# A change to a kernel

A Trainium2 kernel in raw Bass. Each change is traced through the code before it is run; then its result is given, and at the end why.

## The inputs

From the reference program:

~~~python
kernel_name = 'mk_macaron_d1_jaxref_r8_b58ce0'
_drawn_inputs = setup_inputs
def setup_inputs(seed: int=0):
    np.random.seed(seed)
    _w = jnp.asarray
    def _L0_attn_setup():
        import jax, jax.numpy as jnp
        import numpy as np
        D_MODEL, N_HEADS, N_KV, HEAD_DIM, D_LAT = (128, 8, 2, 128, 32)
        N_REP = N_HEADS // N_KV
        B, T = (2, 256)
        key = jax.random.key(seed)
        ks = jax.random.split(key, 8)
        s = lambda fan_in: 1.0 / np.sqrt(fan_in)
        return {'x': jax.random.normal(ks[0], (B, T, D_MODEL), jnp.float32), 'wq': jax.random.normal(ks[1], (D_MODEL, N_HEADS * HEAD_DIM), jnp.float32) * s(D_MODEL), 'wk_down': jax.random.normal(ks[2], (D_MODEL, N_KV * D_LAT), jnp.float32) * s(D_MODEL), 'wv_down': jax.random.normal(ks[3], (D_MODEL, N_KV * D_LAT), jnp.float32) * s(D_MODEL), 'wk_up': jax.random.normal(ks[4], (D_LAT, HEAD_DIM), jnp.float32) * s(D_LAT), 'wv_up': jax.random.normal(ks[5], (D_LAT, HEAD_DIM), jnp.float32) * s(D_LAT), 'wo': jax.random.normal(ks[6], (N_HEADS * HEAD_DIM, D_MODEL), jnp.float32) * s(N_HEADS * HEAD_DIM)}
    _L0_attn_in = _L0_attn_setup()
    def _L0_ffn_setup():
        import jax, jax.numpy as jnp
        import numpy as np
        TOP_K = 2
        EPS = 1e-10
        key = jax.random.key(seed)
        k1, k2, k3, k4 = jax.random.split(key, 4)
        B, S, H, E = (4, 256, 128, 8)
        tokens = jax.random.normal(k1, (B, S, H), dtype=jnp.float32)
        router_w = jax.random.normal(k2, (E, H), dtype=jnp.float32) * (1.0 / np.sqrt(H))
        router_b = jax.random.normal(k3, (E,), dtype=jnp.float32) * 0.01
        expert_weights = jax.random.normal(k4, (E, H, H), dtype=jnp.float32) * (1.0 / np.sqrt(H))
        return {'tokens': tokens, 'router_w': router_w, 'router_b': router_b, 'expert_weights': expert_weights}
    _L0_ffn_in = _L0_ffn_setup()
    _d = {'L0_attn_x': _L0_attn_in['x'], 'L0_attn_wq': _L0_attn_in['wq'], 'L0_attn_wk_down': _L0_attn_in['wk_down'], 'L0_attn_wv_down': _L0_attn_in['wv_down'], 'L0_attn_wk_up': _L0_attn_in['wk_up'], 'L0_attn_wv_up': _L0_attn_in['wv_up'], 'L0_attn_wo': _L0_attn_in['wo'], 'L0_ffn_router_w': _L0_ffn_in['router_w'], 'L0_ffn_router_b': _L0_ffn_in['router_b'], 'L0_ffn_expert_weights': _L0_ffn_in['expert_weights']}
    _x0 = _d['L0_attn_x']
    _d['L0_attn_x'] = jax.random.normal(jax.random.fold_in(jax.random.key(seed), 1), (4, 1024, 128), dtype=_x0.dtype)
    del _x0
    return _d
def setup_inputs(seed=0):
    import zlib
    import numpy as np
    out = dict(_drawn_inputs(seed))
    spreads = {}
    factors = {}
    for name, (base, spread) in spreads.items():
        noise = np.random.default_rng([zlib.crc32(name.encode()), seed]).standard_normal(out[name].shape)
        drawn = base * np.exp(spread * noise) if base else spread * noise
        out[name] = jnp.asarray(drawn.astype(out[name].dtype))
    for name, factor in factors.items():
        out[name] = (out[name] * factor).astype(out[name].dtype)
    return out
~~~

## The kernel

This version passes the check below. Parts that the changes do not touch are left out, as marked.

~~~python
from contextlib import ExitStack
import concourse.bass as bass
from concourse import mybir
F32 = mybir.dt.float32
F32R = mybir.dt.float32r
BF16 = mybir.dt.bfloat16
FP16 = mybir.dt.float16
ALU = mybir.AluOpType
ACT = mybir.ActivationFunctionType
AX = mybir.AxisListType
NB, T, D = 4, 1024, 128
P = 128
NT = T // P
CH = 512
NC = T // CH
TC = CH // P
NE = 8
NH, NKV, DL = 8, 2, 32
NR = NH // NKV
NU = NH * NC
SCALE = float(D) ** -0.5
# ... lines 22 to 24 left out
MROW = 3 * DL
KROWS = MROW + 2
VCOLS = 3 * DL + 1
BLOCKS = [(c, j) for c in range(NC) for j in range(TC * (c + 1))]
MBLOCKS = [(i, k) for i in range(NT) for k in range(i // TC + 1)]
NBL = len(BLOCKS)
NS = NH * NBL
GS = NS // NKV
# ... lines 33 to 37 left out
NP = 8
NST = 2
MX, ST, OB, FB = 0, 2, 4, 5
NFB = 3
# ... lines 42 to 44 left out
LOAD = 4
FRONT = 8
BACK = FRONT + 34
STACK_1 = 3
VALUES_1 = STACK_1 + PV_LAG
POWER = 4
# ... lines 51 to 54 left out
LOGITS = 14
ROUTE = 16
PICK = 3
ROUTE_SLOTS = 4
Y_BACK = 73
# ... lines 60 to 66 stand in the diff
N_DMA = 16
JOBS = 2 * NT
CONST_STEPS = 9
def last_block(u):
    h, c = divmod(u, NC)
# ... lines 72 to 90 left out
for _m in range(NS):
    if _m % NBL == MAX_LEAD - NBL - ROW_LEAD:
        ENTRIES.append(("row", _m // NBL - 1))
    ENTRIES.append(("block", _m))
ENTRY = {e: n for n, e in enumerate(ENTRIES)}
assert len(ENTRIES) % 2 == 0
def at(k, s):
# ... lines 98 to 103 stand in the diff
def timeline(engine, slot, front, join, back):
    for s in range(CUT, CUT + NS):
        front(0, s)
    def run(k, lo, hi):
        for s in range(lo, hi):
# ... lines 109 to 116 left out
    run(0, -MAX_LEAD, CUT + NS)
    with engine.Fori(1, NB - 1) as k:
        run(k, CUT, CUT + NS)
    run(NB - 1, CUT, CUT + NS)
    for s in range(CUT, CUT + NS):
# ... lines 122 to 124 left out
def macaron(nc, x, wq, wk_down, wv_down, wk_up, wv_up, wo, router_w, router_b, experts, out):
    ctx = ExitStack()
    with ctx:
        def sb(name, shape, dt=F32):
            return ctx.enter_context(nc.sbuf_tensor(name, shape, dt))
        def sem(name):
            return ctx.enter_context(nc.semaphore(name))
        def sems(name, n):
            return [sem(f"{name}{i}") for i in range(n)]
        bank = [ctx.enter_context(nc.psum_tensor(f"bank{i}", [P, CH], F32)) for i in range(8)]
        ident = sb("ident", [P, P])
# ... lines 136 to 140 left out
        wq_sb = sb("wq_sb", [P, NH, D])
        wk_up_sb = sb("wk_up_sb", [DL, D])
        wv_up_sb = sb("wv_up_sb", [DL, D])
        wo_sb = sb("wo_sb", [P, NH, D])
        down_sb = sb("down_sb", [P, 2 * NKV * DL])
        rw_sb = sb("rw_sb", [NE, D])
        rb_sb = sb("rb_sb", [P, NE])
        we_sb = sb("we_sb", [P, NE * D])
        wqT = sb("wqT", [P, NH * D])
        upT = sb("upT", [P, 2 * DL])
        aq_hi = sb("aq_hi", [P, NH * DL], F32R)
        aq_lo = sb("aq_lo", [P, NH * DL], F32R)
        down_hi = sb("down_hi", [P, 2 * NKV * DL], F32R)
        down_lo = sb("down_lo", [P, 2 * NKV * DL], F32R)
        we_hi = sb("we_hi", [P, NE * D], F32R)
        we_lo = sb("we_lo", [P, NE * D], F32R)
        rw_hi = sb("rw_hi", [P, NE], F32R)
        rw_lo = sb("rw_lo", [P, NE], F32R)
        wo_lat = sb("wo_lat", [P, NKV, D])
        x0 = sb("x0", [P, NT, D])
        x1 = sb("x1", [P, NT, D])
        x1_kept = sb("x1_kept", [P, NT, D])
        x2 = sb("x2", [P, NT, D])
        x3 = sb("x3", [P, NT, D])
# ... lines 165 to 170 left out
        xn = sb("xn", [P, NT, D])
        xT_hi = sb("xT_hi", [P, 2, T], F32R)
        xT_lo = sb("xT_lo", [P, 2, T], F32R)
        g_l = sb("g_l", [P, NT, NE])
        g_s = sb("g_s", [P, NT, NE])
        g_e = sb("g_e", [P, NT, NE])
        g_k = sb("g_k", [P, NT, NE])
        g_1 = sb("g_1", [P, NT, NE])
# ... lines 179 to 186 stand in the diff
        k_hi = sb("k_hi", [NKV * DL, T], F32R)
        k_lo = sb("k_lo", [NKV * DL, T], F32R)
        q_stack = sb("q_stack", [KROWS, NH, T], F32R)
        k_stack = sb("k_stack", [KROWS, NKV, T], F32R)
        v_lat = sb("v_lat", [P, NT, NKV, DL])
        v_parts = sb("v_parts", [P, NT, NKV, VCOLS + 1], BF16)
        v_rest = sb("v_rest", [P, NT, DL])
        m_part = sb("m_part", [P, NH, 2, NT])
        m_fin = sb("m_fin", [P, NH, NT])
        mT = sb("mT", [NT, NH, P])
        mT_hi = sb("mT_hi", [NT, NH, P], F32R)
        mT_lo = sb("mT_lo", [NT, NH, P], F32R)
        prob = sb("prob", [P, NP, CH])
        prob_lo = sb("prob_lo", [P, NP, CH], FP16)
        o_sum = sb("o_sum", [P, 2, TC, DL])
# ... lines 202 to 208 stand in the diff
        prep_act = sem("prep_act")
        prep_dve = sem("prep_dve")
        x_loaded = sem("x_loaded")
        bn_done = sems("bn_done", 3)
        stat_step = sems("stat_step", 3)
        rstd_step = sems("rstd_step", 3)
        xn_ready = sems("xn_ready", 3)
        xT_psum = sems("xT_psum", 3)
        xhi_ready = sems("xhi_ready", 3)
        xlo_ready = sems("xlo_ready", 3)
        logits_done = sems("logits_done", 2)
# ... lines 220 to 227 stand in the diff
        kept = sem("kept")
        q_done = sem("q_done")
        k_done = sem("k_done")
        v_done = sem("v_done")
        qhi_ready = sem("qhi_ready")
        qlo_ready = sem("qlo_ready")
        khi_ready = sem("khi_ready")
        klo_ready = sem("klo_ready")
        v_ready = sem("v_ready")
        v_step = sems("v_step", NKV)
        stacked = sems("stacked", NH)
        mx_done = sem("mx_done")
        mx_red = sem("mx_red")
        m_merged = sem("m_merged")
        mT_psum = sem("mT_psum")
        mT_ready = sem("mT_ready")
        mlo_ready = sem("mlo_ready")
        m_row = sems("m_row", 2)
        st_done = sem("st_done")
        p_ready = sem("p_ready")
        split_done = {True: sem("split_pool"), False: sem("split_dve")}
        pv_done = sem("pv_done")
        norm_step = sem("norm_step")
        yT_psum = sem("yT_psum")
        yT_ready = sem("yT_ready")
        attn_done = sem("attn_done")
        x2_ready = sem("x2_ready")
        CREDIT = 1
        def per_expert(ap):
            return ap.unsqueeze(2).to_broadcast([P, NT, NE])
        def upper_half(s, w):
            return prob[:, s % NP, :].bitcast(BF16)[:, 1:2 * w:2]
        def cols(c):
            return slice(c * CH, (c + 1) * CH)
        def others_tiles(b, f):
            if f == 0:
                return (b - 2) * NT + CREDIT
            return min(b + 3, NB) * NT if isinstance(b, int) else (b + 3) * NT
# ... lines 266 to 286 stand in the diff
                    sp.dma_start(k_stack[n * DL:(n + 1) * DL, g, :].bitcast(F32),
                                 part[rows, :].bitcast(F32)).then_inc(stacked[g * NR], N_DMA)
                for r in range(NR):
                    rows = slice(r * DL, (r + 1) * DL)
                    for n, part in enumerate((q_hi, q_lo, q_hi)):
                        sp.dma_start(q_stack[n * DL:(n + 1) * DL, g * NR + r, :].bitcast(F32),
                                     part[rows, g, :].bitcast(F32)).then_inc(stacked[g * NR + r], N_DMA)
            def slot(k, s):
                b, ls = at(k, s + ROW_LEAD)
                if ls % NBL == 0 and real(b):
                    h = ls // NBL
                    sp.wait_ge(mlo_ready, b * NH + h + 1)
                    for n, part in enumerate((mT_hi, mT_lo)):
                        sp.dma_start(q_stack[MROW + n:MROW + n + 1, h, :].bitcast(F32),
                                     part[:, h, :].bitcast(F32)).then_inc(m_row[h % 2], N_DMA)
                b, ls = at(k, s)
                if real(b):
                    if ls == STACK_1:
                        stack(b, 1)
                    if ls == KEEP:
                        need(sp, x2_ready, b * NC)
# ... lines 308 to 318 stand in the diff
                pass
            def back(b, s):
                if s == BACK + Y[1] + job_slot(JOBS - 1) + PICK + 1:
                    tokens = out[bass.ds(b, 1)].rearrange("o (t p) d -> p (o t) d", p=P)
                    sp.wait_ge(tile_done[1], (b + 1) * NT + CREDIT)
                    sp.dma_start(tokens, x3[:])\
                        .then_inc(stored, N_DMA)
            timeline(sp, slot, front, join, back)
            sp.wait_ge(stored, NB * N_DMA + CREDIT)
        @block.gpsimd
        def _(pool):
            steps = [0]
            def step(ins):
                ins.then_inc(const_step, 1)
                steps[0] += 1
                pool.wait_ge(const_step, steps[0])
# ... lines 335 to 337 left out
            step(nc.gpsimd.memset(ident[:], 0.0))
            select(ident[:], 0, [[-1, P]], 1)
# ... lines 340 to 346 left out
            assert steps[0] == CONST_STEPS
            def norm_power(b, l):
# ... lines 349 to 351 left out
                nc.gpsimd.tensor_tensor(shift[:, l], neg_mean[:, l], rstd[:, l], ALU.mult).then_inc(rstd_step[l], 1)
            def finish_tile(b, f, t, dst):
                if t == 0:
                    if f == 1:
# ... lines 356 to 371 stand in the diff
                if j is not None and j % 2:
                    finish_tile(b, f, j // 2, dst)
            def slot(k, s):
                b, ls = at(k, s + ROW_LEAD)
                if ls % NBL == 0 and real(b):
                    h = ls // NBL
                    pool.wait_ge(mT_ready, b * 2 * NH + 2 * h + 2)
# ... lines 379 to 381 left out
                if real(b) and on_pool(ls):
                    w = CH - offset(ls)
                    pool.wait_ge(p_ready, b * NS + ls + 1)
                    nc.gpsimd.tensor_tensor(prob_lo[:, ls % NP, 0:w], prob[:, ls % NP, 0:w],
                                            upper_half(ls, w), ALU.subtract).then_inc(split_done[True], 1)
            def front(b, s):
                if s == FRONT + POWER:
                    norm_power(b, 0)
                if s == LN1 + POWER:
                    norm_power(b, 1)
                expert_piece(b, 0, s - FRONT - Y[0], x1)
            def join(b, s):
                pass
            def back(b, s):
                if s == BACK + POWER:
                    norm_power(b, 2)
                expert_piece(b, 1, s - BACK - Y[1], x3)
            timeline(pool, slot, front, join, back)
        @block.scalar
# ... lines 401 to 419 stand in the diff
                    if l == 0:
                        need(act, xT_psum[1], b * NC)
                    elif l == 1:
                        act.wait_ge(xT_psum[0], (b + 1) * NC)
                        need(act, xT_psum[2], (b - 1) * NC)
                    else:
                        act.wait_ge(xT_psum[0], min(b + 3, NB) * NC if isinstance(b, int) else (b + 3) * NC)
                        act.wait_ge(xT_psum[1], min(b + 2, NB) * NC if isinstance(b, int) else (b + 2) * NC)
                for t in range(2 * n, 2 * n + 2):
                    nc.scalar.activation(xn[:, t, :], src[:, t, :], ACT.Identity, bias=shift[:, l, t:t + 1],
                                         scale=rstd[:, l, t:t + 1]).then_inc(xn_ready[l], 1)
            def high_part(b, l, c):
                if c == 0:
                    if l == 0:
                        need(act, v_done, b)
# ... lines 435 to 439 left out
                copy(xT_hi[:, l // 2, cols(c)], bank[FB + c][:]).then_inc(xhi_ready[l], 1)
            def norm_piece(b, l, src, n):
                if 0 <= n - XN < NT // 2:
                    normalise(b, l, src, n - XN)
                if n in (XT, XT + XT_STEP):
# ... lines 445 to 451 stand in the diff
                    act.wait_ge(gate_step[f], (b + 1) * GATE_STEPS)
                    need(act, tile_done[1 - f], others_tiles(b, f))
                if t < 2:
                    need(act, tile_done[f], b * NT + f * CREDIT)
                else:
# ... lines 457 to 464 stand in the diff
                nc.scalar.activation(g_e[:], g_s[:], ACT.Exp).then_inc(gate_exp[f], 1)
            def slot(k, s):
                b, ls = at(k, s + ROW_LEAD)
                if ls % NBL == 0 and real(b):
                    h = ls // NBL
                    act.wait_ge(mT_psum, b * NH + h + 1)
                    src = bank[MX + ENTRY["row", h if h < NH - 1 else -1] % 2][0:NT, 0:P]
                    copy(mT[:, h, :], src).then_inc(mT_ready, 1)
                    copy(mT_hi[:, h, :], src).then_inc(mT_ready, 1)
                b, ls = at(k, s)
                if real(b):
                    w = CH - offset(ls)
                    act.wait_ge(st_done, b * NS + ls + 1)
                    need(act, pv_done, b * NS + ls - NP + 1)
                    nc.scalar.activation(prob[:, ls % NP, 0:w], bank[ST + ls % NST][:, 0:w], ACT.Exp,
                                         scale=SCALE).then_inc(p_ready, 1)
            def front(b, s):
# ... lines 482 to 487 stand in the diff
                    for h in range(NH):
                        need(act, stacked[h], b * N_DMA * (6 if h % NR == 0 else 3))
                    for c in range(NC):
                        act.wait_ge(k_done, b * NC + c + 1)
                        copy(k_hi[:, cols(c)], bank[FB + c][0:NKV * DL, :]).then_inc(khi_ready, 1)
                if 1 <= s - PROJ <= NKV * NC:
                    n = s - PROJ - 1
                    g, c = divmod(n, NC)
                    act.wait_ge(q_done, b * NKV * NC + n + 1)
                    copy(q_hi[:, g, cols(c)], bank[FB + (n + 2) % NFB][:]).then_inc(qhi_ready, 1)
                if s == PROJ + NKV * NC + 1:
                    act.wait_ge(v_done, b + 1)
                    need(act, v_step[1], b * 4)
                    copy(v_lat[:].rearrange("p t g l -> p (t g l)"), bank[FB][:]).then_inc(v_ready, 1)
            def join(b, s):
                n = s - JOIN
                if 0 <= n < NKV * NC:
                    g, c = divmod(n, NC)
                    act.wait_ge(yT_psum, b * NKV * NC + n + 1)
                    copy(yT[:, g, cols(c)], bank[FB + n % NFB][:]).then_inc(yT_ready, 1)
# ... lines 508 to 514 left out
        def _(dve):
            V = nc.vector
            for e in range(NE):
                V.memset(rank[:, e:e + 1], float(NE - e)).then_inc(set_up, 1)
            V.memset(m_part[:], -3e38).then_inc(set_up, 1)
            V.memset(v_parts[:, :, :, VCOLS - 1:VCOLS], 1.0).then_inc(set_up, 1)
            V.memset(k_stack[MROW:KROWS, :, :].bitcast(F32), -1.0).then_inc(set_up, 1)
            V.memset(g_r[:, 0, :], 0.0).then_inc(y_done[1], CREDIT)
            V.memset(g_r[:, 1, :], 0.0).then_inc(tile_done[1], CREDIT)
# ... lines 524 to 537 stand in the diff
            dve.wait_ge(stored, CREDIT)
            def halves(l, src, tiles):
                for t in tiles:
                    V.bn_stats(stats[:, l, t, :], src[:, t, :]).then_inc(bn_done[l], 1)
            def statistics(b, l, lo, hi):
# ... lines 543 to 550 left out
                step(0, V.tensor_tensor, neg_mean[:, l], mean_e, mean_o, ALU.add)
                step(1, V.tensor_tensor, diff[:, l], mean_e, mean_o, ALU.subtract)
                step(2, V.tensor_tensor, diff[:, l], diff[:, l], diff[:, l], ALU.mult)
                step(3, V.tensor_tensor, var_eps[:, l], sq_e, sq_o, ALU.add)
                step(4, V.tensor_scalar, diff[:, l], diff[:, l], 0.25, LN_EPS, ALU.mult, ALU.add)
                step(5, V.scalar_tensor_tensor, out=var_eps[:, l], in0=var_eps[:, l], scalar=1.0 / D, in1=diff[:, l],
                     op0=ALU.mult, op1=ALU.add)
                step(6, V.tensor_scalar, neg_mean[:, l], neg_mean[:, l], -0.5, None, ALU.mult)
            def low_part(b, l, c):
                dve.wait_ge(xhi_ready[l], b * NC + c + 1)
                low(xT_lo[:, l // 2, cols(c)], bank[FB + c][:], xT_hi[:, l // 2, cols(c)]).then_inc(xlo_ready[l], 1)
# ... lines 562 to 574 left out
            def routing(b, f, lo, hi):
# ... lines 576 to 602 left out
                step(16, V.scalar_tensor_tensor, out=r[4], in0=r[4], scalar=EPS, in1=r[5],
                     op0=ALU.mult, op1=ALU.add)
                step(17, V.reciprocal, r[4], r[4])
                step(18, V.tensor_tensor, r[5], r[5], r[4], ALU.mult)
                step(19, V.tensor_scalar, r[6], r[5], EPS, 2.0, ALU.max, ALU.mult)
                step(20, V.reciprocal, r[6], r[6])
                step(21, V.tensor_scalar, r[7], r[5], EPS, 1.0, ALU.mult, ALU.add)
                step(22, V.tensor_tensor, r[7], r[7], r[6], ALU.mult)
                step(23, V.tensor_tensor, r[7], r[7], r[4], ALU.mult)
                step(24, V.tensor_tensor, gate[:, f], g_l[:], per_expert(r[7]), ALU.mult)
            def combine(b, f, j, src):
                t = j // 2
                if t == 0:
                    dve.wait_ge(gate_step[f], (b + 1) * GATE_STEPS)
                    need(dve, tile_done[1 - f], others_tiles(b, f))
                if t < 2:
                    need(dve, tile_done[f], b * NT + f * CREDIT)
# ... lines 620 to 640 stand in the diff
                    dve.wait_ge(tile_done[0], b * NT + j // 2 + 1)
                    halves(1, dst, [j // 2])
            def slot(k, s):
                b, ls = at(k, s - NORM_LAG)
                if real(b) and ls in UNIT_ENDS:
                    u = UNIT_ENDS[ls]
                    h, c = divmod(u, NC)
                    dve.wait_ge(pv_done, b * NS + ls + 1)
                    o = bank[OB][:, 0:TC * VCOLS].rearrange("p (t v) -> p t v", t=TC)
                    V.reciprocal(rden[:, u % 2, :], o[:, :, 3 * DL]).then_inc(norm_step, 1)
                    V.tensor_reduce(out=o_sum[:, u % 2], in_=o[:, :, 0:3 * DL].rearrange("p t (n l) -> p t l n", n=3),
                                    op=ALU.add, axis=AX.X).then_inc(norm_step, 1)
                    dve.wait_ge(norm_step, b * 3 * NU + 3 * u + 2)
                    if u == 0:
                        need(dve, yT_psum, b * NKV * NC)
                    V.tensor_tensor(y_lat[:, c * TC:(c + 1) * TC, h, :], o_sum[:, u % 2],
                                    rden[:, u % 2, :].unsqueeze(2).to_broadcast([P, TC, DL]), ALU.mult)\
                        .then_inc(norm_step, 1)
                b, ls = at(k, s + MAX_LEAD - 1)
                if real(b) and ls % NBL == NBL - 1:
                    h = ls // NBL
                    dve.wait_ge(mx_red, b * NS + ls + 1)
# ... lines 663 to 665 left out
                if real(b):
                    h, (i, kc) = ls // NBL, MBLOCKS[ls % NBL]
                    w = min(CH, (i + 1) * P - kc * CH)
                    dve.wait_ge(mx_done, b * NS + ls + 1)
                    V.reduce_max(m_part[:, h, kc, i:i + 1], bank[MX + ENTRY["block", ls] % 2][:, 0:w], AX.X).then_inc(mx_red, 1)
                b, ls = at(k, s)
                if real(b) and not on_pool(ls):
                    w = CH - offset(ls)
                    dve.wait_ge(p_ready, b * NS + ls + 1)
# ... lines 675 to 678 left out
            def value_parts(b, g):
                part = [v_parts[:, :, g, n * DL:(n + 1) * DL] for n in range(3)]
                if g == 0:
                    dve.wait_ge(v_ready, b + 1)
                need(dve, pv_done, (b - 1) * NS + (g + 1) * GS)
# ... lines 684 to 689 left out
                V.tensor_tensor(part[2], v_rest[:], part[1], ALU.subtract).then_inc(v_step[g], 1)
            def route_slice(b, f, n):
                per = -(-GATE_STEPS // ROUTE_SLOTS)
                routing(b, f, n * per, min(GATE_STEPS, (n + 1) * per))
            def front(b, s):
# ... lines 695 to 702 stand in the diff
                    for c in range(NC):
                        dve.wait_ge(khi_ready, b * NC + c + 1)
                        low(k_lo[:, cols(c)], bank[FB + c][0:NKV * DL, :], k_hi[:, cols(c)]).then_inc(klo_ready, 1)
                if 2 <= s - PROJ <= NKV * NC + 1:
                    n = s - PROJ - 2
# ... lines 708 to 714 stand in the diff
                if 0 <= c < NC:
                    dve.wait_ge(attn_done, b * NC + c + 1)
                    if c == 0:
                        dve.wait_ge(kept, (b + 1) * N_DMA)
                    tiles = slice(c * TC, (c + 1) * TC)
                    V.tensor_tensor(x2[:, tiles, :], bank[FB + c + 1][:].rearrange("p (t d) -> p t d", t=TC),
                                    x1_kept[:, tiles, :], ALU.add).then_inc(x2_ready, 1)
# ... lines 722 to 724 left out
                norm_piece(b, 2, x2, s - BACK)
                if 0 <= s - BACK - ROUTE < ROUTE_SLOTS:
                    route_slice(b, 1, s - BACK - ROUTE)
                expert_piece(b, 1, s - BACK - Y[1], x2, x3)
            timeline(dve, slot, front, join, back)
# ... lines 730 to 757 stand in the diff
            def transposes(b, l, c):
                if l == 0 and c == 0:
                    need(pe, v_ready, b)
                    need(pe, qlo_ready, b * NKV * NC)
                    need(pe, x2_ready, (b - 1) * NC)
                if l == 1 and c == 0:
                    need(pe, gate_step[1], (b - 2) * GATE_STEPS + 1)
                if l == 2 and c == 0:
                    layer_read(0, min(b + 3, NB) if isinstance(b, int) else b + 3)
                    pe.wait_ge(x2_ready, (b + 1) * NC)
                pe.wait_ge(xn_ready[l], b * NT + (c + 1) * TC)
                for i in range(TC):
                    last = nc.tensor.transpose(bank[FB + c][:, i * P:(i + 1) * P], xn[:, c * TC + i, :], ident[:])
                last.then_inc(xT_psum[l], 1)
            def three(dst, lhs, rhs):
                mm(dst, lhs[0], rhs[0], start=True, stop=False)
                mm(dst, lhs[0], rhs[1], start=False, stop=False)
                return mm(dst, lhs[1], rhs[0], start=False, stop=True)
            def both(hi, lo, *at):
                return hi[at], lo[at]
            def x_part(f, t):
                return both(xT_hi, xT_lo, slice(None), f, slice(t * P, (t + 1) * P))
            def router(b, f, l):
                pe.wait_ge(xlo_ready[l], (b + 1) * NC)
                for t in range(NT):
                    last = three(bank[FB][:, t * NE:(t + 1) * NE], x_part(f, t), (rw_hi[:], rw_lo[:]))
                last.then_inc(logits_done[f], 1)
            def expert_products(b, f, j):
# ... lines 786 to 792 stand in the diff
                    if f == 1:
                        batches = min(b + 3, NB) if isinstance(b, int) else b + 3
                        pe.wait_ge(v_ready, batches)
                        pe.wait_ge(qlo_ready, batches * NKV * NC)
                three(bank[FB + j % NFB][:], x_part(f, t), both(we_hi, we_lo, slice(None), cols(half)))\
                    .then_inc(y_done[f], 1)
            def bank_of(b, entry):
# ... lines 800 to 802 left out
                if what == "block":
                    need(pe, mx_red, before * NS + i + 1)
                else:
                    need(pe, mT_ready, (before * NH + i + 1) * 2)
                return bank[MX + n % 2]
            def maximum(b, ls):
# ... lines 809 to 811 left out
                if ls % NBL == 0:
                    pe.wait_ge(stacked[h], (b + 1) * N_DMA * (6 if h % NR == 0 else 3))
                into = bank_of(b, ("block", ls))
                last = mm(into[:, 0:w], q_stack[0:MROW, h, i * P:(i + 1) * P],
                          k_stack[0:MROW, h // NR, kc * CH:kc * CH + w], start=True, stop=not diagonal)
                if diagonal:
                    last = mm(into[:, w - P:w], ident_b[:], mask_qk[:], start=False, stop=True)
                last.then_inc(mx_done, 1)
            def scores(b, ls):
                h, (c, j) = ls // NBL, BLOCKS[ls % NBL]
                off = offset(ls)
                if ls % NBL == 0:
                    pe.wait_ge(m_row[h % 2], (b * NH // 2 + h // 2 + 1) * 2 * N_DMA)
                need(pe, p_ready, b * NS + ls - NST + 1)
                last = mm(bank[ST + ls % NST][:, 0:CH - off], k_stack[:, h // NR, j * P:(j + 1) * P],
                          q_stack[:, h, c * CH + off:(c + 1) * CH], start=True, stop=not diagonal(ls))
                if diagonal(ls):
                    last = mm(bank[ST + ls % NST][:, 0:P], ident_b[:], mask_kq[:], start=False, stop=True)
                last.then_inc(st_done, 1)
            def values(b, ls):
# ... lines 832 to 835 left out
                if ls % GS == 0:
                    pe.wait_ge(v_step[ls // GS], (b + 1) * 4)
                mine = on_pool(ls)
                pe.wait_ge(split_done[mine], b * splits(NS - 1, mine) + splits(ls, mine))
                if first:
                    need(pe, norm_step, (b * NU + h * NC + c) * 3)
                v = v_parts[:, j, h // NR, 0:VCOLS]
                hi = upper_half(ls, w)
                for n, i in enumerate(range(off // P, TC)):
                    acc = bank[OB][:, i * VCOLS:(i + 1) * VCOLS]
                    mm(acc, hi[:, n * P:(n + 1) * P], v, start=first and i == 0, stop=False, skip_group_check=True)
                    last = mm(acc, prob_lo[:, ls % NP, n * P:(n + 1) * P], v, start=False,
                              stop=final and i == TC - 1, skip_group_check=True)
                last.then_inc(pv_done, 1)
            def slot(k, s):
                b, ls = at(k, s + ROW_LEAD)
                if ls % NBL == 0 and real(b):
                    h = ls // NBL
                    pe.wait_ge(m_merged, b * NH + h + 1)
                    if h < NH - 1:
                        into = bank_of(b, ("row", h))
                    elif isinstance(b, int) and b == NB - 1:
# ... lines 858 to 860 left out
                    nc.tensor.transpose(into[0:NT, 0:P], m_fin[:, h, :], ident[:]).then_inc(mT_psum, 1)
# ... lines 862 to 870 left out
                        values(b, ls)
            def norm_piece(b, l, n):
                if n in (XT, XT + XT_STEP):
                    transposes(b, l, (n - XT) // XT_STEP)
# ... lines 875 to 886 stand in the diff
                              both(xT_hi, xT_lo, slice(None), 0, cols(c))).then_inc(k_done, 1)
                if 1 <= s - PROJ <= NKV * NC:
                    n = s - PROJ - 1
                    g, c = divmod(n, NC)
                    if n in (1, 2):
                        pe.wait_ge(klo_ready, b * NC + n)
                    elif n == 3:
                        pe.wait_ge(qlo_ready, b * NKV * NC + 1)
                    three(bank[FB + (n + 2) % NFB][:], both(aq_hi, aq_lo, slice(None), slice(g * P, (g + 1) * P)),
                          both(xT_hi, xT_lo, slice(None), 0, cols(c))).then_inc(q_done, 1)
                if s == PROJ + NKV * NC + 1:
                    pe.wait_ge(qlo_ready, b * NKV * NC + 2)
                    for t in range(NT):
                        last = three(bank[FB][:, t * nk:(t + 1) * nk], x_part(0, t), (down_hi[:, nk:], down_lo[:, nk:]))
                    last.then_inc(v_done, 1)
            def join(b, s):
                n = s - JOIN
                if n == 0:
                    pe.wait_ge(norm_step, (b + 1) * NU * 3)
                    need(pe, tile_done[1], b * NT + CREDIT)
                    pe.wait_ge(v_ready, min(b + 2, NB) if isinstance(b, int) else b + 2)
                    pe.wait_ge(qlo_ready, (min(b + 2, NB) if isinstance(b, int) else b + 2) * NKV * NC)
                if 0 <= n < NKV * NC:
# ... lines 910 to 912 left out
                    for i in range(TC):
                        last = nc.tensor.transpose(bank[FB + n % NFB][:, i * P:(i + 1) * P],
                                                   y_lat[:, c * TC + i, g * NR:(g + 1) * NR, :]
                                                   .rearrange("p r l -> p (r l)"), ident[:])
                    last.then_inc(yT_psum, 1)
                if n == NKV * NC:
                    pe.wait_ge(yT_ready, (b + 1) * NKV * NC)
                    for c in range(NC):
                        for i in range(TC):
                            t = c * TC + i
                            for g in range(NKV):
                                last = mm(bank[FB + c + 1][:, i * D:(i + 1) * D], yT[:, g, t * P:(t + 1) * P],
                                          wo_lat[:, g, :], start=g == 0, stop=g == NKV - 1)
                        last.then_inc(attn_done, 1)
# ... lines 927 to 949 left out
~~~

## The check

Each version is built for the chip and then run in the instruction-level simulator with its race detector on. The run must end, and the outputs must be finite and agree with the reference within bounds. A version can fail by a data race, a semaphore race, a deadlock, NaN or inf, wrong values, a read of memory that it has not written, or a refusal by the build. The simulator fills memory that was never written with NaN and refuses most reads of bytes that still belong to an earlier tile.

## Change 1, to the kernel above

~~~diff
--- before.py
+++ after.py
@@ -60,7 +60,8 @@
 Y = [18, Y_BACK - BACK]
 LN1 = FRONT + Y[0] + 25
 PROJ = LN1 + XT + XT_STEP + 3
-STACK_0 = PROJ + 7
+STACK_0 = PROJ + 4
+VALUES_0 = PROJ + 7
 HALF = NE // 2
 STAT_STEPS = 7
 GATE_STEPS = 25
@@ -98,6 +99,8 @@
     return k + s // NS if s // NS else k, s % NS
 def real(b):
     return not isinstance(b, int) or 0 <= b < NB
+def is_first(b):
+    return isinstance(b, int) and b == 0
 def need(engine, semaphore, value):
     if not isinstance(value, int) or value > 0:
         engine.wait_ge(semaphore, value)
@@ -179,8 +182,8 @@
         g_2 = sb("g_2", [P, NT, NE])
         g_r = sb("g_r", [P, 8, NT])
         gate = sb("gate", [P, 2, NT, NE])
-        dve_sum = sb("dve_sum", [P, 2, 2, D])
-        scaled = sb("scaled", [P, 2, 2, 2, D])
+        scaled = sb("scaled", [P, 2, HALF, D])
+        dve_sum = sb("dve_sum", [P, 2, 3, D])
         pair_sum = sb("pair_sum", [P, 2, 2, D])
         q_hi = sb("q_hi", [P, NKV, T], F32R)
         q_lo = sb("q_lo", [P, NKV, T], F32R)
@@ -202,7 +205,11 @@
         rden = sb("rden", [P, 2, TC])
         y_lat = sb("y_lat", [P, NT, NH, DL])
         yT = sb("yT", [P, NKV, T])
-        w_loaded = sem("w_loaded")
+        small_loaded = sem("small_loaded")
+        we_loaded = sem("we_loaded")
+        rb_loaded = sem("rb_loaded")
+        wq_loaded = sem("wq_loaded")
+        wo_loaded = sem("wo_loaded")
         const_step = sem("const_step")
         set_up = sem("set_up")
         prep_pe = sem("prep_pe")
@@ -220,8 +227,8 @@
         gate_step = sems("gate_step", 2)
         gate_exp = sems("gate_exp", 2)
         y_done = sems("y_done", 2)
+        act_picked = sems("act_picked", 2)
         dve_picked = sems("dve_picked", 2)
-        act_picked = sems("act_picked", 2)
         pair_step = sems("pair_step", 2)
         tile_done = sems("tile_done", 2)
         stored = sem("stored")
@@ -266,21 +273,28 @@
         block = ctx.enter_context(nc.Block())
         @block.sync
         def _(sp):
-            sp.dma_start(wk_up_sb[:], wk_up).then_inc(w_loaded, N_DMA)
-            sp.dma_start(wv_up_sb[:], wv_up).then_inc(w_loaded, N_DMA)
-            sp.dma_start(rw_sb[:], router_w).then_inc(w_loaded, N_DMA)
-            sp.dma_start(rb_sb[:], router_b.unsqueeze(0).to_broadcast([P, NE])).then_inc(w_loaded, N_DMA)
-            sp.dma_start(wq_sb[:], wq.rearrange("m (h d) -> m h d", h=NH)).then_inc(w_loaded, N_DMA)
+            def load(b):
+                tokens = x[bass.ds(b, 1)].rearrange("o (t p) d -> p (o t) d", p=P)
+                need(sp, tile_done[0], b * NT)
+                sp.dma_start(x0[:], tokens).then_inc(x_loaded, N_DMA)
+            load(0)
+            sp.dma_start(rw_sb[:], router_w).then_inc(small_loaded, N_DMA)
+            sp.dma_start(wk_up_sb[:], wk_up).then_inc(small_loaded, N_DMA)
+            sp.dma_start(wv_up_sb[:], wv_up).then_inc(small_loaded, N_DMA)
+            sp.dma_start(down_sb[:, 0:NKV * DL], wk_down).then_inc(small_loaded, N_DMA)
+            sp.dma_start(down_sb[:, NKV * DL:], wv_down).then_inc(small_loaded, N_DMA)
             sp.dma_start(we_sb[:].rearrange("h (e d) -> h e d", e=NE),
-                         experts.rearrange("e h d -> h e d")).then_inc(w_loaded, N_DMA)
-            sp.dma_start(down_sb[:, 0:NKV * DL], wk_down).then_inc(w_loaded, N_DMA)
-            sp.dma_start(down_sb[:, NKV * DL:], wv_down).then_inc(w_loaded, N_DMA)
-            sp.dma_start(wo_sb[:], wo.rearrange("(h d) n -> d h n", h=NH)).then_inc(w_loaded, N_DMA)
+                         experts.rearrange("e h d -> h e d")).then_inc(we_loaded, N_DMA)
+            sp.dma_start(rb_sb[:], router_b.unsqueeze(0).to_broadcast([P, NE])).then_inc(rb_loaded, N_DMA)
+            sp.dma_start(wq_sb[:], wq.rearrange("m (h d) -> m h d", h=NH)).then_inc(wq_loaded, N_DMA)
+            sp.dma_start(wo_sb[:], wo.rearrange("(h d) n -> d h n", h=NH)).then_inc(wo_loaded, N_DMA)
             def stack(b, g):
                 need(sp, st_done, (b - 1) * NS + (g + 1) * GS)
                 need(sp, mx_done, (b - 1) * NS + (g + 1) * GS)
                 if g == 0:
                     sp.wait_ge(klo_ready, b * NC + NC)
+                    sp.wait_ge(qlo_ready, b * NKV * NC + NC)
+                else:
                     sp.wait_ge(qlo_ready, b * NKV * NC + NKV * NC)
                 rows = slice(g * DL, (g + 1) * DL)
                 for n, part in enumerate((k_hi, k_hi, k_lo)):
@@ -308,11 +322,8 @@
                         sp.wait_ge(tile_done[0], (b + 1) * NT)
                         sp.dma_start(x1_kept[:], x1[:]).then_inc(kept, N_DMA)
             def front(b, s):
-                if s == LOAD:
-                    tokens = x[bass.ds(b, 1)].rearrange("o (t p) d -> p (o t) d", p=P)
-                    need(sp, tile_done[0], b * NT)
-                    sp.dma_start(x0[:], tokens)\
-                        .then_inc(x_loaded, N_DMA)
+                if s == LOAD and not is_first(b):
+                    load(b)
                 if s == STACK_0:
                     stack(b, 0)
             def join(b, s):
@@ -356,16 +367,15 @@
                         pool.wait_ge(stored, b * N_DMA + CREDIT)
                     else:
                         need(pool, kept, b * N_DMA)
-                both = pair_sum[:, t % 2]
+                pair = pair_sum[:, t % 2]
                 step = b * 2 * NT + 2 * t
-                pool.wait_ge(act_picked[f], (b * NT + t + 1) * HALF)
-                nc.gpsimd.tensor_tensor(both, scaled[:, t % 2, 0], scaled[:, t % 2, 1], ALU.add)\
+                pool.wait_ge(dve_picked[f], (b * NT + t + 1) * HALF)
+                nc.gpsimd.tensor_tensor(pair, dve_sum[:, t % 2, 1:3], scaled[:, t % 2, 2:4], ALU.add)\
                     .then_inc(pair_step[f], 1)
-                pool.wait_ge(dve_picked[f], (b * NT + t + 1) * HALF)
                 pool.wait_ge(pair_step[f], step + 1)
-                nc.gpsimd.tensor_tensor(both, both, dve_sum[:, t % 2], ALU.add).then_inc(pair_step[f], 1)
+                nc.gpsimd.tensor_tensor(pair[:, 0], pair[:, 0], pair[:, 1], ALU.add).then_inc(pair_step[f], 1)
                 pool.wait_ge(pair_step[f], step + 2)
-                nc.gpsimd.tensor_tensor(dst[:, t, :], pair_sum[:, t % 2, 0], pair_sum[:, t % 2, 1], ALU.add)\
+                nc.gpsimd.tensor_tensor(dst[:, t, :], pair[:, 0], dve_sum[:, t % 2, 0], ALU.add)\
                     .then_inc(tile_done[f], 1)
             def expert_piece(b, f, n, dst):
                 j = JOB_AT.get(n - PICK)
@@ -401,19 +411,22 @@
         def _(act):
             def copy(dst, src):
                 return nc.scalar.activation(dst, src, ACT.Copy)
-            act.wait_ge(w_loaded, 9 * N_DMA)
-            copy(we_hi[:], we_sb[:]).then_inc(prep_act, 1)
-            copy(down_hi[:], down_sb[:]).then_inc(prep_act, 1)
-            act.wait_ge(prep_pe, 1)
-            copy(upT[:], bank[0][:, 0:2 * DL]).then_inc(prep_act, 1)
-            copy(rw_hi[:], bank[0][:, 2 * DL:2 * DL + NE]).then_inc(prep_act, 1)
-            for n in range(2):
-                act.wait_ge(prep_pe, 2 + n)
-                copy(wqT[:, cols(n)], bank[1 + n][:]).then_inc(prep_act, 1)
-            act.wait_ge(prep_pe, 4)
-            copy(aq_hi[:], bank[3][:, 0:NH * DL]).then_inc(prep_act, 1)
-            act.wait_ge(prep_pe, 5)
-            copy(wo_lat[:].rearrange("p g n -> p (g n)"), bank[4][:, 0:NKV * D]).then_inc(prep_act, 1)
+            def prepare_first():
+                act.wait_ge(prep_pe, 1)
+                copy(upT[:], bank[0][:, 0:2 * DL]).then_inc(prep_act, 1)
+                copy(rw_hi[:], bank[0][:, 2 * DL:2 * DL + NE]).then_inc(prep_act, 1)
+                copy(down_hi[:], down_sb[:]).then_inc(prep_act, 1)
+                act.wait_ge(we_loaded, N_DMA)
+                copy(we_hi[:], we_sb[:]).then_inc(prep_act, 1)
+            def prepare_rest():
+                for n in range(2):
+                    act.wait_ge(prep_pe, 2 + n)
+                    copy(wqT[:, cols(n)], bank[1 + n][:]).then_inc(prep_act, 1)
+                act.wait_ge(prep_pe, 4)
+                copy(aq_hi[:], bank[3][:, 0:NH * DL]).then_inc(prep_act, 1)
+                act.wait_ge(prep_pe, 5)
+                copy(wo_lat[:].rearrange("p g n -> p (g n)"), bank[4][:, 0:NKV * D]).then_inc(prep_act, 1)
+            prepare_first()
             def normalise(b, l, src, n):
                 if n == 0:
                     act.wait_ge(rstd_step[l], b * 2 + 2)
@@ -445,7 +458,7 @@
                     high_part(b, l, (n - XT) // XT_STEP)
             def expert_piece(b, f, n):
                 j = JOB_AT.get(n - PICK)
-                if j is None or j % 2 == 0:
+                if j is None or j % 2:
                     return
                 t = j // 2
                 if t == 0:
@@ -457,8 +470,8 @@
                     act.wait_ge(tile_done[f], b * NT + t - 1 + f * CREDIT)
                 act.wait_ge(y_done[f], b * JOBS + j + 1 + f * CREDIT)
                 for i in range(HALF):
-                    nc.scalar.activation(scaled[:, t % 2, i // 2, i % 2, :], bank[FB + j % NFB][:, i * D:(i + 1) * D],
-                                         ACT.Copy, scale=gate[:, f, t, HALF + i:HALF + i + 1])\
+                    nc.scalar.activation(scaled[:, t % 2, i, :], bank[FB + j % NFB][:, i * D:(i + 1) * D],
+                                         ACT.Copy, scale=gate[:, f, t, i:i + 1])\
                         .then_inc(act_picked[f], 1)
             def gate_exponent(b, f):
                 act.wait_ge(gate_step[f], b * GATE_STEPS + 3)
@@ -482,6 +495,8 @@
                 norm_piece(b, 0, x0, s - FRONT)
                 if s == FRONT + ROUTE:
                     gate_exponent(b, 0)
+                    if is_first(b):
+                        prepare_rest()
                 expert_piece(b, 0, s - FRONT - Y[0])
                 norm_piece(b, 1, x1, s - LN1)
                 if s == PROJ:
@@ -524,14 +539,17 @@
             V.memset(g_r[:, 2, :], 0.0).then_inc(stored, CREDIT)
             def low(dst, src, hi):
                 return V.tensor_tensor(dst, src, hi.bitcast(F32), ALU.subtract)
-            dve.wait_ge(prep_act, 1)
-            low(we_lo[:], we_sb[:], we_hi[:]).then_inc(prep_dve, 1)
-            dve.wait_ge(prep_act, 2)
-            low(down_lo[:], down_sb[:], down_hi[:]).then_inc(prep_dve, 1)
-            dve.wait_ge(prep_act, 4)
-            low(rw_lo[:], bank[0][:, 2 * DL:2 * DL + NE], rw_hi[:]).then_inc(prep_dve, 1)
-            dve.wait_ge(prep_act, 7)
-            low(aq_lo[:], bank[3][:, 0:NH * DL], aq_hi[:]).then_inc(prep_dve, 1)
+            def prepare_first():
+                dve.wait_ge(prep_act, 2)
+                low(rw_lo[:], bank[0][:, 2 * DL:2 * DL + NE], rw_hi[:]).then_inc(prep_dve, 1)
+                dve.wait_ge(prep_act, 3)
+                low(down_lo[:], down_sb[:], down_hi[:]).then_inc(prep_dve, 1)
+                dve.wait_ge(prep_act, 4)
+                low(we_lo[:], we_sb[:], we_hi[:]).then_inc(prep_dve, 1)
+                dve.wait_ge(rb_loaded, N_DMA)
+            def prepare_rest():
+                dve.wait_ge(prep_act, 7)
+                low(aq_lo[:], bank[3][:, 0:NH * DL], aq_hi[:]).then_inc(prep_dve, 1)
             dve.wait_ge(set_up, NE + 3)
             dve.wait_ge(tile_done[1], CREDIT)
             dve.wait_ge(y_done[1], CREDIT)
@@ -620,21 +638,18 @@
                 else:
                     dve.wait_ge(tile_done[f], b * NT + t - 1 + f * CREDIT)
                 dve.wait_ge(y_done[f], b * JOBS + j + 1 + f * CREDIT)
+                dve.wait_ge(act_picked[f], (b * NT + t) * HALF + 2)
+                sums = [dve_sum[:, t % 2, i, :] for i in range(3)]
+                addends = [src[:, t, :], scaled[:, t % 2, 0, :], scaled[:, t % 2, 1, :], sums[0]]
                 for e in range(HALF):
-                    y = bank[FB + j % NFB][:, e * D:(e + 1) * D]
-                    w = gate[:, f, t, e:e + 1]
-                    acc = dve_sum[:, t % 2, e % 2, :]
-                    if e >= 2:
-                        dve.wait_ge(dve_picked[f], (b * NT + t) * HALF + e - 1)
-                    if e == 1:
-                        ins = V.tensor_scalar(acc, y, w, None, ALU.mult)
-                    else:
-                        ins = V.scalar_tensor_tensor(out=acc, in0=y, scalar=w, in1=acc if e else src[:, t, :],
-                                                     op0=ALU.mult, op1=ALU.add)
-                    ins.then_inc(dve_picked[f], 1)
+                    if e == HALF - 1:
+                        dve.wait_ge(dve_picked[f], (b * NT + t) * HALF + 1)
+                    V.scalar_tensor_tensor(out=sums[e % 3], in0=bank[FB + j % NFB][:, e * D:(e + 1) * D],
+                                           scalar=gate[:, f, t, HALF + e:HALF + e + 1], in1=addends[e],
+                                           op0=ALU.mult, op1=ALU.add).then_inc(dve_picked[f], 1)
             def expert_piece(b, f, n, src, dst):
                 j = JOB_AT.get(n - PICK)
-                if j is not None and j % 2 == 0:
+                if j is not None and j % 2:
                     combine(b, f, j, src)
                 j = JOB_AT.get(n - PICK - 2)
                 if j is not None and j % 2 and f == 0:
@@ -695,8 +710,12 @@
                 if s == FRONT:
                     dve.wait_ge(x_loaded, (b + 1) * N_DMA)
                 norm_piece(b, 0, x0, s - FRONT)
+                if is_first(b) and s == FRONT + POWER:
+                    prepare_first()
                 if 0 <= s - FRONT - ROUTE < ROUTE_SLOTS:
                     route_slice(b, 0, s - FRONT - ROUTE)
+                if is_first(b) and s == LN1 + POWER:
+                    prepare_rest()
                 expert_piece(b, 0, s - FRONT - Y[0], x0, x1)
                 norm_piece(b, 1, x1, s - LN1)
                 if s == PROJ + 1:
@@ -708,7 +727,7 @@
                     g, c = divmod(n, NC)
                     dve.wait_ge(qhi_ready, b * NKV * NC + n + 1)
                     low(q_lo[:, g, cols(c)], bank[FB + (n + 2) % NFB][:], q_hi[:, g, cols(c)]).then_inc(qlo_ready, 1)
-                if s == STACK_0:
+                if s == VALUES_0:
                     value_parts(b, 0)
             def join(b, s):
                 c = s - JOIN - NKV * NC - 1
@@ -730,28 +749,32 @@
         @block.tensor
         def _(pe):
             mm = nc.tensor.matmul
-            pe.wait_ge(const_step, CONST_STEPS)
-            pe.wait_ge(w_loaded, 9 * N_DMA)
-            nc.tensor.transpose(bank[0][:, 0:DL], wk_up_sb[:], ident[0:DL, 0:DL])
-            nc.tensor.transpose(bank[0][:, DL:2 * DL], wv_up_sb[:], ident[0:DL, 0:DL])
-            nc.tensor.transpose(bank[0][:, 2 * DL:2 * DL + NE], rw_sb[:], ident[0:NE, 0:NE]).then_inc(prep_pe, 1)
-            for n in range(2):
-                for i in range(NH // 2):
-                    last = nc.tensor.transpose(bank[1 + n][:, i * P:(i + 1) * P], wq_sb[:, n * NH // 2 + i, :],
-                                               ident[:])
+            def prepare_first():
+                pe.wait_ge(const_step, CONST_STEPS)
+                pe.wait_ge(small_loaded, 5 * N_DMA)
+                nc.tensor.transpose(bank[0][:, 0:DL], wk_up_sb[:], ident[0:DL, 0:DL])
+                nc.tensor.transpose(bank[0][:, DL:2 * DL], wv_up_sb[:], ident[0:DL, 0:DL])
+                nc.tensor.transpose(bank[0][:, 2 * DL:2 * DL + NE], rw_sb[:], ident[0:NE, 0:NE])\
+                    .then_inc(prep_pe, 1)
+            def prepare_rest():
+                pe.wait_ge(wq_loaded, N_DMA)
+                for n in range(2):
+                    for i in range(NH // 2):
+                        last = nc.tensor.transpose(bank[1 + n][:, i * P:(i + 1) * P], wq_sb[:, n * NH // 2 + i, :],
+                                                   ident[:])
+                    last.then_inc(prep_pe, 1)
+                pe.wait_ge(prep_act, 6)
+                for h in range(NH):
+                    last = mm(bank[3][:, h * DL:(h + 1) * DL], wqT[:, h * D:(h + 1) * D], upT[:, 0:DL],
+                              start=True, stop=True)
                 last.then_inc(prep_pe, 1)
-            pe.wait_ge(prep_act, 6)
-            for h in range(NH):
-                last = mm(bank[3][:, h * DL:(h + 1) * DL], wqT[:, h * D:(h + 1) * D], upT[:, 0:DL],
-                          start=True, stop=True)
-            last.then_inc(prep_pe, 1)
-            for h in range(NH):
-                g, r = divmod(h, NR)
-                last = mm(bank[4][r * DL:(r + 1) * DL, g * D:(g + 1) * D], upT[:, DL:2 * DL], wo_sb[:, h, :],
-                          start=True, stop=True)
-            last.then_inc(prep_pe, 1)
-            pe.wait_ge(prep_act, 8)
-            pe.wait_ge(prep_dve, 4)
+                pe.wait_ge(wo_loaded, N_DMA)
+                for h in range(NH):
+                    g, r = divmod(h, NR)
+                    last = mm(bank[4][r * DL:(r + 1) * DL, g * D:(g + 1) * D], upT[:, DL:2 * DL], wo_sb[:, h, :],
+                              start=True, stop=True)
+                last.then_inc(prep_pe, 1)
+            prepare_first()
             def layer_read(f, batches):
                 need(pe, dve_picked[f], batches * NT * HALF)
                 need(pe, act_picked[f], batches * NT * HALF)
@@ -786,7 +809,7 @@
                 t, half = divmod(j, 2)
                 if j >= NFB:
                     t, half = divmod(j - NFB, 2)
-                    pe.wait_ge(act_picked[f] if half else dve_picked[f], (b * NT + t + 1) * HALF)
+                    pe.wait_ge(dve_picked[f] if half else act_picked[f], (b * NT + t + 1) * HALF)
                     t, half = divmod(j, 2)
                 elif j == 0:
                     pe.wait_ge(gate_step[f], b * GATE_STEPS + 1)
@@ -875,12 +898,19 @@
             def front(b, s):
                 norm_piece(b, 0, s - FRONT)
                 if s == FRONT + LOGITS:
+                    if is_first(b):
+                        pe.wait_ge(prep_dve, 3)
                     router(b, 0, 0)
+                    if is_first(b):
+                        prepare_rest()
                 if s - FRONT - Y[0] in JOB_AT:
                     expert_products(b, 0, JOB_AT[s - FRONT - Y[0]])
                 norm_piece(b, 1, s - LN1)
                 nk = NKV * DL
                 if s == PROJ:
+                    if is_first(b):
+                        pe.wait_ge(prep_act, 8)
+                        pe.wait_ge(prep_dve, 4)
                     pe.wait_ge(xlo_ready[1], (b + 1) * NC)
                     for c in range(NC):
                         three(bank[FB + c][0:nk, :], (down_hi[:, 0:nk], down_lo[:, 0:nk]),
~~~

### Trace

1. Hunks in order.
 - Constants: `STACK_0` becomes `PROJ + 4`; `VALUES_0 = PROJ + 7` is new.
 - `is_first(b)` is new.
 - `scaled` is reshaped to [P,2,4,D], and `dve_sum` grows from [P,2,2,D] to [P,2,3,D].
 - `w_loaded` is split into five semaphores, and the declarations of `act_picked` and `dve_picked` are reordered.
 - SP: `load(0)` comes first, the weight DMAs are regrouped, and `stack` gets a weaker `qlo_ready` wait for g == 0.
 - Pool `finish_tile`: new operands, one wait removed.
 - ACT: preparation is split in two; expert jobs move to even `j`, gates 0..3.
 - DVE: preparation is split; `combine` moves to odd `j`, gates 4..7, and reads `scaled`.
 - PE: preparation is split; the pick wait is swapped; waits are added at `LOGITS` and `PROJ`.

2. Preparation counts. ACT increments `prep_act` as upT 1, rw_hi 2, down_hi 3, we_hi 4, wqT 5 and 6, aq_hi 7, wo_lat 8. DVE waits 2 for rw_hi, 3 for down_hi, 4 for we_hi and 7 for aq_hi, so each `low` has its high part. PE waits `prep_act` 6 before the aq products, which covers upT and wqT. `prep_pe` runs 1; 2, 3; 4; 5 and matches ACT's `2 + n`, 4 and 5. These agree.

3. Does each loaded buffer have a wait? PE waits `small_loaded` at 5 * 16 = 80 over exactly five DMAs, the full count of all of them. ACT reads `down_sb` after `prep_pe` 1, hence after that wait. ACT waits `we_loaded` for `we_sb`, and DVE's read of it follows through `prep_act` 4. `rb_sb` is covered by `dve.wait_ge(rb_loaded, N_DMA)` at slot 12, before routing at 24. `wq_sb` and `wo_sb` have PE waits.

4. Can the split preparation lock up? In the prologue for b = 0, DVE at s = 12 waits for `prep_act` 4, which ACT reaches with no help from DVE. PE at s = 22 waits `prep_dve` 3, runs the router, then `prepare_rest`, stopping at `prep_act` 6. ACT reaches `prepare_rest` at s = 24 after `gate_exponent`, whose `gate_step[0]` of 3 comes from DVE routing fed by the router, already issued. ACT's waits for 4 and 5 then follow PE. DVE takes aq at s = 55, and PE waits for 8 and 4 at `PROJ`. There is no cycle.

5. PSUM in the preparation: banks 0 to 4 are used, while the front uses banks 5 to 7. The slots that write banks 0 to 4 come after `front(0, s)` in `timeline`. The waits `prep_act` 8 and `prep_dve` 4 at `PROJ` stand before them and cover every preparation read. Bank 0 is read by DVE after both ACT copies; bank 3 likewise after count 7. The skill's PSUM page warns that two engines on one bank and quadrant collide; the waits keep them apart.

6. `stack(b, 0)` now waits `qlo_ready` at b*4 + 2. Since `g, c = divmod(n, NC)`, n = 0 and 1 are g = 0, both column halves, and g = 0 reads only `part[rows, 0, :]`. DVE's low part for n waits `qhi_ready` n + 1, so `q_hi` is covered too. DVE makes n = 1 at `PROJ + 3`, before `PROJ + 4`. `stack(b, 1)` waits b*4 + 4. `value_parts` keeps its old slot. Lines 72 to 90 are left out, so whether anything there depends on `STACK_0` is not visible.

7. `load(0)` replaces `LOAD` for b = 0 only; `not is_first(b)` blocks a second load, and `x_loaded` still counts 16 per batch.

8. PE's bank reuse: `j >= NFB` looks at j - 3. For j = 3 that is job 0, half 0, now read by ACT: wait `act_picked` 4. For j = 4 it is job 1, half 1, read by DVE: `dve_picked` 4. For j = 15, job 12 is tile 6, half 0: `act_picked` 28. The swap fits.

9. DVE `combine`, b = 0, f = 0, t = 0, j = 1: it waits `act_picked` at 2, so `scaled[:,0,0]` and `scaled[:,0,1]` are done. e = 0 writes sums[0] with `src`; e = 1 writes sums[1] with scaled 0; e = 2 writes sums[2] with scaled 1; e = 3 waits `dve_picked` 1 and adds into sums[0]. `e % 3` sends e = 3 back to index 0, as intended. The sum of eight experts then closes once scaled 2 and 3 are added. For t >= 2 the wait `tile_done` t - 1 means tile t - 2 has been finished, so reuse of the two halves is safe. All operands are legal for VectorE, with at most one tensor input from PSUM.

10. Pool for the same tile reads `dve_sum[:, t % 2, 1:3]` and `scaled[:, t % 2, 2:4]`. What orders ACT's writes at i = 2 and i = 3 before that read? The removed line was `pool.wait_ge(act_picked[f], (b * NT + t + 1) * HALF)`, value 4. The line that stays is `dve_picked[f]` at 4. DVE's own knowledge of ACT is `(b * NT + t) * HALF + 2`, value 2 at t = 0. That covers i = 0 and i = 1 only.

11. Is there another path? DVE also waits `y_done` for j = 1, an increment by PE. PE's job 1 has j < NFB and no wait on picks. For a middle tile, t = 4, job 9 looks at job 6, tile 3: `act_picked` 16, while i = 2 and 3 of tile 4 are increments 19 and 20. The last tile, job 15, gives 28, against 31 and 32 needed. So PE never carries tile t's last two.

12. Could slot traffic order it? In steady batches ACT issues softmax activations after the picks, and Pool waits `p_ready` on its blocks, which may carry the order. `timeline` runs `front(0, s)` alone first, with no slots, so no `p_ready` exists during the first layer of batch 0. ACT's next semaphore there is the next tile's `act_picked`, which arrives too late to order this tile. Pool's other waits in `finish_tile` at f = 0 are `kept` (value 0, dropped) and its own `pair_step`. Nothing orders ACT's writes of `scaled[:,0,2:4]` with Pool's read.

13. Does timing hide it? ACT has two short activations left while DVE runs four operations, so values would probably be right, and NaN is unlikely. A race detector judges ordering, and the skill's architecture page says engines run in parallel and synchronise only through semaphores.

14. Other costs: `dve_sum` grows by 1 KiB per partition; the total cannot be formed. Pool operands are all in SBUF.

15. Weighing: preparation, loading and stacking close. The missing `act_picked` order on `scaled[:, t % 2, 2:4]` exists from the first tile of the prologue, on every schedule. The forecast is a data race between ScalarE's write and GpSimd's read; the remaining doubt is whether the detector sees an order the printed lines do not.

Verdict before the run: it fails with a data race (chance of passing: 12 in 100).

### Result

The version failed with a data race.

~~~text
RaceCondition: Single-core race (core 0)
READ(scaled) without proper synchronization with prior op WRITE(scaled) which is Activation instruction #22, but this READ is only synchronized with Activation instructions through #21.
Prior Instruction I-1628 : ACT Activation out=[dt.float32@scaled_set+256:[[1024, 128], [1, 128]]] in=[dt.float32@bank5_set+256:[[512, 128], [1, 128]], 0, dt.float32@gate_set+2:[[128, 128], [1, 1]], 0] func=ActivationFunctionType.Copy  update:S[act_picked0]++1
Current Instruction I-352 :  PL TensorTensor wait:S[dve_picked0]>=4 out=[dt.float32@pair_sum_set:[[512, 128], [1, 256]]] in=[dt.float32@dve_sum_set+128:[[768, 128], [1, 256]], dt.float32@scaled_set+256:[[1024, 128], [1, 256]]] op=AluOpType.add  update:S[pair_step0]++1
~~~

## Trying a fix

Step 10 found this: GpSimd's `wait:S[dve_picked0]>=4` reaches Activation only through #21, while #22 writes `scaled+256`. A repair can supply the full `act_picked` count of the tile. Pool's first add is the place, since DVE needs only two of the four products.

~~~diff
--- before.py
+++ after.py
@@ -370,4 +370,5 @@
                 pair = pair_sum[:, t % 2]
                 step = b * 2 * NT + 2 * t
+                pool.wait_ge(act_picked[f], (b * NT + t + 1) * HALF)
                 pool.wait_ge(dve_picked[f], (b * NT + t + 1) * HALF)
                 nc.gpsimd.tensor_tensor(pair, dve_sum[:, t % 2, 1:3], scaled[:, t % 2, 2:4], ALU.add)\
~~~

For tile t the added wait counts all four ScalarE products, so both slices that Pool reads are finished, and `tile_done` again follows every pick. ScalarE's picks wait only for tile t - 2, so no cycle arises. The remaining risk is a second fault that the race hid, in the earlier `STACK_0` or in the preparation moved beside the first layer; the printed counts there close, so a pass is likely. Chance of passing: 87 in 100.

The patched version passed the check.

The run confirms that the wait put back on `act_picked` in `finish_tile` removes the race and that no other fault shows in the check; the patched version was not run on a chip. The patch cures the fault and gives up one wait that the change had dropped. VectorE's wait before its picks could carry the full count instead. The forecast's "ScalarE's picks wait only for tile t - 2" is too narrow: they also wait for `y_done[f]`, at t = 0 for `gate_step[f]` and `tile_done[1 - f]`, and for t < 2 on the earlier batches' `tile_done[f]`. The patched run ends, so no cycle follows from these in it.

## Why change 1 failed

The deciding rule is in the Trainium skill's architecture page: engines synchronise only through semaphores, and unsynchronised access is a real hazard. An order passed on through VectorE is worth no more than what VectorE's own waits carry, directly or through other engines, here `act_picked` 2 at t = 0. Before the change, Pool's own `pool.wait_ge(act_picked[f], (b * NT + t + 1) * HALF)` protected these reads. A chip could read stale `scaled` values; no run on a chip is shown.

The trace in hindsight. Steps 10 to 12 decided it, and they hold: VectorE's wait covers i = 0 and 1, and during the first layer of batch 0 the picking order reaches Pool by no other path. The failing run settles step 15's doubt whether some unprinted order exists. The `timeline` loop that runs `front(0, s)` alone is printed, but step 12's claim about the first layer also rested on `CUT` and `JOB_AT`, which are left out. Step 6 left `STACK_0` uses open; the patched version keeps `PROJ + 4` and passes the check. Step 13's guess that values would probably be right was not run.

To carry over. When a direct wait on a producer is removed because another engine's semaphore is meant to carry the order, compare the value that engine itself waited for with the last element the consumer reads, here 2 against 4.
